# A change to a kernel

A Trainium2 kernel in raw Bass for eight cores. Each change is traced through the code before it is run; then its result is given, and at the end why.

## The inputs

From the reference program:

~~~python
kernel_name = 'mk_sandwich_d1_jaxref_4096_1839da'
def setup_inputs(seed: int = 0):
    np.random.seed(seed)
    _w = jnp.asarray
    def _L0_attn_setup():
        import math
        import jax, jax.numpy as jnp
        import numpy as np
        NUM_HEADS = 32
        HIDDEN = 4096
        HEAD_DIM = HIDDEN // NUM_HEADS
        NEG_INF = -1e+30
        def _alibi_slopes(n: int) -> jnp.ndarray:
            cp2 = 2 ** math.floor(math.log2(n))
            base = 2.0 ** (-2.0 ** (-(math.log2(cp2) - 3)))
            slopes = base ** np.arange(1, cp2 + 1, dtype=np.float64)
            if cp2 != n:
                extra_base = 2.0 ** (-2.0 ** (-(math.log2(2 * cp2) - 3)))
                rem = min(cp2, n - cp2)
                extra = extra_base ** np.arange(1, 1 + 2 * rem, 2, dtype=np.float64)
                slopes = np.concatenate([slopes, extra])
            return jnp.asarray(slopes, dtype=jnp.float32)
        key = jax.random.key(seed)
        k1, k2, k3 = jax.random.split(key, 3)
        B, S = (2, 2048)
        hidden_states = jax.random.normal(k1, (B, S, HIDDEN), dtype=jnp.float32)
        Wqkv = jax.random.normal(k2, (HIDDEN, NUM_HEADS * HEAD_DIM + 2 * HEAD_DIM), dtype=jnp.float32) * 0.02
        Wo = jax.random.normal(k3, (HIDDEN, HIDDEN), dtype=jnp.float32) * 0.02
        return {'hidden_states': hidden_states, 'Wqkv': Wqkv, 'Wo': Wo}
    _L0_attn_in = _L0_attn_setup()
    def _L0_ffn_setup():
        import jax, jax.numpy as jnp
        import numpy as np
        import math
        D = 4096
        TOKENS = (4, 2048)
        P = 0.8
        def conn_dense(kernel, x):
            w = jnp.where(kernel, jnp.asarray(1.0, x.dtype), jnp.asarray(-1.0, x.dtype))
            return x @ w
        def ei_dense(x, kernel, scale, p):
            in_dim = x.shape[-1]
            ne = round(in_dim * p)
            x_exc = x[..., :ne]
            x_inh = x[..., ne:]
            xx = jnp.concatenate([x_exc, -p / (1.0 - p) * x_inh], axis=-1)
            return scale * conn_dense(kernel, xx)
        key = jax.random.key(seed)
        ks = jax.random.split(key, 4)
        x = jax.random.normal(ks[0], (*TOKENS, D), dtype=jnp.float32)
        k0 = jax.random.bernoulli(ks[1], 0.5, (D, D))
        k1 = jax.random.bernoulli(ks[2], 0.5, (D, D))
        k2 = jax.random.bernoulli(ks[3], 0.5, (D, D))
        s = jnp.asarray(1.0 / math.sqrt(D), dtype=jnp.float32)
        return {'x': x, 'k0': k0, 's0': s, 'k1': k1, 's1': s, 'k2': k2, 's2': s}
    _L0_ffn_in = _L0_ffn_setup()
    _d = {
        "L0_attn_hidden_states": _L0_attn_in["hidden_states"],
        "L0_attn_Wqkv": _L0_attn_in["Wqkv"],
        "L0_attn_Wo": _L0_attn_in["Wo"],
        "L0_ffn_k0": _L0_ffn_in["k0"],
        "L0_ffn_s0": _L0_ffn_in["s0"],
        "L0_ffn_k1": _L0_ffn_in["k1"],
        "L0_ffn_s1": _L0_ffn_in["s1"],
        "L0_ffn_k2": _L0_ffn_in["k2"],
        "L0_ffn_s2": _L0_ffn_in["s2"],
    }
    _x0 = _d["L0_attn_hidden_states"]
    _d["L0_attn_hidden_states"] = jax.random.normal(jax.random.fold_in(jax.random.key(seed), 1), (8, 2048, 4096), dtype=_x0.dtype)
    del _x0
    return _d
~~~

## The kernel

This version passes the check below. Parts that the changes do not touch are left out, as marked.

~~~python
import math
import contextlib
import numpy as np
import ml_dtypes
import concourse.bass as bass
import concourse.mybir as mybir
from concourse.bass_utils import run_bass_kernel_spmd
F32 = mybir.dt.float32
BF16 = mybir.dt.bfloat16
U8 = mybir.dt.uint8
U32 = mybir.dt.uint32
F8 = mybir.dt.float8e4
AF = mybir.ActivationFunctionType
ALU = mybir.AluOpType
D = 4096
# ... lines 16 to 32 left out
KIB = 512
GA, GB, QO = 0, 56 * KIB, 112 * KIB
XN = 56 * KIB
G0 = 80 * KIB
Y0 = (40 * KIB, 48 * KIB, 88 * KIB, 96 * KIB)
RAW = (32 * KIB, 36 * KIB, 71 * KIB, 75 * KIB)
CODE = tuple((40 + 4 * n) * KIB for n in range(4))
MADE = tuple((56 + 5 * n) * KIB for n in range(3))
HP = 28 * KIB
SLOT = 4 * KIB
# ... lines 43 to 48 stand in the diff
SLOPES = _slopes()
def _tier(h):
    if h < 4:
# ... lines 52 to 88 left out
LN_AT = {("wo", 0): (0, 1), ("qkv", 1): (1, 0), ("wo", 1): (0, 2),
# ... lines 90 to 97 left out
LN_ORDER = {0: (0, 1, 2, 3), 1: (0, 2, 1, 3), 2: (0, 1, 2, 3)}
BASE, EVAB, QB, JB = {}, {}, {}, {}
_n = _ea = _q = _j3 = 0
for _st in ORDER:
    BASE[_st], EVAB[_st], QB[_st], JB[_st] = _n, _ea, _q, _j3
# ... lines 103 to 110 left out
XUSE = [(0, 0, tl) for tl in range(4)]
# ... lines 112 to 121 left out
X_POOL = ([(1, 3, tl) for tl in LN_ORDER[1]]
          + [(2, 2, tl) for tl in range(4)] + [(2, 3, tl) for tl in range(4)])
def x_queue(use):
    return 1 if use in X_POOL else 0
def x_count(use, kind=None):
    same = [x for x in XUSE[4:] if x_queue(x) == x_queue(use)
            and kind in (None, x[0])]
    return same.index(use) + 1
# ... lines 130 to 154 left out
def zrow(kind, i, tl):
    return 4 * LNI[kind, i] + LN_ORDER[kind].index(tl)
# ... lines 157 to 166 left out
N_UNITS = 96
# ... lines 168 to 191 left out
def t_slots(stage):
    if stage[0] == "wo":
        if stage in LN2_AT:
            return [15 + 5 * n for n in range(4)], [13 + 5 * n for n in range(4)]
        return [6 + 6 * n for n in range(4)], [4 + 6 * n for n in range(4)]
    if stage[0] == "qkv":
        return [7 + 7 * n for n in range(4)], [5 + 7 * n for n in range(4)]
    return [6 + 6 * n for n in range(4)], [4 + 6 * n for n in range(4)]
def build_program():
# ... lines 201 to 203 left out
    wo_h = nc.dram_tensor("wo", [32, 128, D], F32, kind="ExternalInput").ap()
    k_h = [nc.dram_tensor(f"k{n}", [32, 128, D], U8, kind="ExternalInput").ap()
# ... lines 206 to 214 left out
    w8_h = [nc.dram_tensor(f"w8_{n}", [112, 128, 2048], U8, kind="Internal").ap()
            for n in range(3)]
    wqb_h = nc.dram_tensor("wqb", [34, 128, D], BF16, kind="Internal").ap()
    wob_h = nc.dram_tensor("wob", [32, 128, D], BF16, kind="Internal").ap()
# ... lines 219 to 222 left out
    big = sbt("big", [128, 144 * KIB], BF16)
# ... lines 224 to 226 left out
    xf = sbt("xf", [128, D], F32)
# ... lines 228 to 244 left out
    c1 = sbt("c1", [128, 4, 4], F32)
    bnf = sbt("bnf", [128, 4, 8, 6], F32)
    mvf = sbt("mvf", [128, 4, 2], F32)
    rsf = sbt("rsf", [128, 4], F32)
    rss = sbt("rss", [128, 4], F32)
    cc = sbt("cc", [128, 4], F32)
    cm = sbt("cm", [128, 4], F32)
# ... lines 252 to 255 left out
    def sem(name):
        return ctx.enter_context(nc.semaphore(name))
# ... lines 258 to 261 left out
    sPc = sem("sPc")
# ... lines 263 to 279 left out
    sTr = sem("sTr")
    sTev = sem("sTev")
    sXL = [[sem("sXLS0"), sem("sXLS1")], [sem("sXLP0"), sem("sXLP1")]]
# ... lines 283 to 285 left out
    sO2 = sem("sO2")
    sOUT = [[sem("sOUTS0"), sem("sOUTS1")], [sem("sOUTP0"), sem("sOUTP1")]]
    sWB = [sem(f"sWB{n}") for n in range(NS)]
    sRaw = [sem(f"sRaw{n}") for n in range(4)]
    sCode = sem("sCode")
    sUsed = sem("sUsed")
    sMade = sem("sMade")
    sCSt = [sem(f"sCSt{n}") for n in range(4)]
    sMSt = [sem(f"sMSt{n}") for n in range(3)]
    sE0 = sem("sE0")
    sE1 = sem("sE1")
    sY0 = sem("sY0")
# ... lines 298 to 303 stand in the diff
    AN = tmp[:, 2304:2816].bitcast(BF16).rearrange("p (a t n) -> p a t n", a=2, t=4)
    def piece(n):
        return ring[:, (n % NS) * 1024:(n % NS) * 1024 + 1024]
# ... lines 307 to 310 left out
    def qf(h):
        return big[:, QO + h * TB:QO + (h + 1) * TB]
    def xn_moving(c):
        return big[:, XN:XN + 4 * D].rearrange("p (t f) -> p t f", t=4)[
            :, :, c * 128:(c + 1) * 128]
    def xn_tile(tl, c):
        lo = XN + tl * D + c * 128
# ... lines 318 to 321 left out
    def op_tile(base, slot, hp, c):
        lo = base + hp * HP + slot * SLOT + c * 128
        return big[:, lo:lo + 128]
    def op_half(base, slot, hp):
        lo = base + hp * HP + slot * SLOT
        return big[:, lo:lo + SLOT]
    def ytm(i, tl, lo, hi):
        return big[:, y_off(i, tl) + lo:y_off(i, tl) + hi]
    def y3tm(i, tl, lo, hi):
        return big[:, y3_off(i, tl) + lo:y3_off(i, tl) + hi]
    def zn(kind, i, tl):
        lo = ZNO[tl % 2] if kind == 0 else y_off(i, tl)
        return big[:, lo:lo + D]
    def t_dst(kind, i, tl, r):
        if kind == 0:
            lo = XN + tl * D + r * 1024
        elif i == 0:
            lo = tl * D + r * 1024
        else:
            slot = (0, 3)[tl // 2] if r < 2 else (1, 2)[tl // 2]
            lo = h_base(i) + (tl % 2) * HP + slot * SLOT + (r % 2) * 1024
# ... lines 343 to 350 stand in the diff
    def code(u):
        return big[:, CODE[u % 4]:CODE[u % 4] + 4 * KIB].bitcast(U32)
    def code8(u):
        return big[:, CODE[u % 4]:CODE[u % 4] + 4 * KIB].bitcast(F8)
    def made(u):
        return big[:, MADE[u % 3]:MADE[u % 3] + 5 * KIB].bitcast(U32)
    def x0_moving(c):
        return big[:, 0:4 * D].rearrange("p (t f) -> p t f", t=4)[
            :, :, c * 128:(c + 1) * 128]
    def chunk0(base, c):
        return big[:, base + c * TB:base + (c + 1) * TB]
# ... lines 362 to 369 left out
    class Once:
# ... lines 371 to 373 left out
        def wait_ge(self, s, v):
            if v > self.seen.get(id(s), 0):
                self.seen[id(s)] = v
                self.e.wait_ge(s, v)
    def w8_unit(u, lo, hi):
        n, uu = u // 32, u % 32
        if n < 2:
            rows = w8_h[n][(uu // 2) * 7:(uu // 2) * 7 + 7]
        else:
            rows = w8_h[n].rearrange("(j k q) p f -> j k q p f", j=4, k=7)[
# ... lines 384 to 389 stand in the diff
                    in_=code(u)[:, 0:512].bitcast(U8).rearrange(
                        "p (k f) -> p k f", k=2)).then_inc(sCSt[u % 4], 16)
    def made_store(e, u):
        e.wait_ge(sMade, u + 1)
        e.dma_start(out=w8_unit(u, 0, 5),
                    in_=made(u).bitcast(U8).rearrange("p (k f) -> p k f", k=5)
                    ).then_inc(sMSt[u % 3], 16)
    def all_stored(e):
        for n in range(4):
            e.wait_ge(sCSt[n], 16 * (N_UNITS // 4))
        for n in range(3):
            e.wait_ge(sMSt[n], 16 * (N_UNITS // 3))
# ... lines 402 to 405 left out
    def x_load(e, use):
        kind, i, tl = use
        u = XI[use]
        r0 = i * TB + tl * 128
        src = x1_h if kind == 2 else x_h
        for hf in range(2):
            before = XUSE[u - 1]
            if before[0] < 2:
# ... lines 414 to 425 stand in the diff
        kind, i, tl = use
        r0 = i * TB + tl * 128
        for hf in range(2):
            if kind == 1:
                e.wait_ge(sX1, 2 * N1[use] + hf + 1)
                e.dma_start(out=x1_h[r0:r0 + 128, hf * 2048:(hf + 1) * 2048],
                            in_=xf[:, hf * 2048:(hf + 1) * 2048]
                            ).then_inc(sX1S[x_queue(use)][hf], 16)
# ... lines 434 to 440 stand in the diff
            @blk.sync
            def _(sy):
                for dst, src in ((idt[:], id_h), (onr[:], onr_h),
                                 (tri[:], tri_h), (cs[:], cs_h), (eb[:], eb_h),
                                 (sv1[:], sv_h)):
                    sy.dma_start(out=dst, in_=src).then_inc(sCon, 16)
# ... lines 447 to 462 left out
        with nc.Block() as blk:
            @blk.gpsimd
            def _(gp):
                gw = Once(gp)
                def ring_load(stage):
                    kind, i = stage
                    for m in range(NPIECES[stage]):
                        n = BASE[stage] + m
# ... lines 471 to 473 left out
                        else:
                            src = (wob_h if i else wo_h)[p]
                        if n >= NS:
                            gw.wait_ge(sPc, n - NS + 1)
                            if n - NS < BACK:
                                gp.wait_ge(sWB[n % NS], 16 * back_count(n - NS))
                        gp.dma_start(out=piece(n), in_=src[:, q * 1024:(q + 1) * 1024]
                                     ).then_inc(sW[1][n % NS], 16)
                ring_load(("qkv", 0))
# ... lines 483 to 507 stand in the diff
                    gp.wait_ge(sOUT[1][hf], 16 * 8)
            @blk.sync
            def _(sy):
                sw = Once(sy)
                def ring_load(stage):
                    kind, i = stage
                    layer = FFN.index(kind)
                    for m in range(112):
                        n = BASE[stage] + m
                        sw.wait_ge(sPc, n - NS + 1)
# ... lines 518 to 523 left out
                def write_back(stage, p):
                    dst = wqb_h[QKV_ORDER[p]]
                    for q in range(4):
                        n = BASE[stage] + 4 * p + q
                        sy.wait_ge(sW[1][n % NS], 16 * LAND[n][1])
                        sy.dma_start(out=dst[:, q * 1024:(q + 1) * 1024],
                                     in_=piece(n)).then_inc(sWB[n % NS], 16)
                for tl in range(4):
                    for hf in range(2):
                        sy.dma_start(
                            out=row((0, 0, tl))[:, hf * 2048:(hf + 1) * 2048],
                            in_=x_h[tl * 128:tl * 128 + 128,
                                    hf * 2048:(hf + 1) * 2048]
                            ).then_inc(sRow[tl], 16)
                for p in range(34):
                    write_back(("qkv", 0), p)
                    if p == 5:
                        x_load(sy, (0, 1, 0))
                for tl in range(1, 4):
                    x_load(sy, (0, 1, tl))
                x_load(sy, (1, 0, LN_ORDER[1][0]))
                for n, tl in enumerate(LN_ORDER[1]):
# ... lines 546 to 555 stand in the diff
                        x_load(sy, (2, 0, 0))
                x_store(sy, (2, 0, 0))
                all_stored(sy)
                for stage in ORDER[6:]:
# ... lines 560 to 564 left out
                    if stage in LN_AT:
                        k, li = LN_AT[stage]
                        uses += [(k, li, tl) for tl in LN_ORDER[k]]
                    for use in uses:
                        if use not in X_POOL and use != (2, 0, 0):
# ... lines 570 to 572 left out
            def _(t):
# ... lines 574 to 611 left out
                def att(i, j):
# ... lines 613 to 624 left out
                    bank(S0 + g % 2)
                    t.matmul(pb[S0 + g % 2][:, 0:wd],
                             KT[:, kt * 128:(kt + 1) * 128],
# ... lines 628 to 638 stand in the diff
                            m = t.transpose(pt[b][:, c, :],
                                            src[:, (r * 8 + c) * 128:
# ... lines 641 to 652 stand in the diff
                        b = p % 2
                        bank(b)
                        if p == 1:
                            for q in range(4):
                                landed(BASE[stage] + 4 * p + q)
                            for tl in range(4):
                                for c in range(32):
                                    n = BASE[stage] + 4 * p + c // 8
# ... lines 661 to 665 left out
                                    if tl == 3 and c % 8 == 7:
                                        m.then_inc(sPc, 1)
                        else:
                            out = pb[b][:, :].rearrange("p (t n) -> p t n", t=4)
                            for c in range(32):
                                n = BASE[stage] + 4 * p + c // 8
# ... lines 672 to 676 left out
                                             start=(c == 0), stop=(c == 31))
                                if c % 8 == 7:
                                    m.then_inc(sPc, 1)
# ... lines 680 to 689 stand in the diff
                        for g in range(4):
                            p = 4 * s + g
                            if s == 0:
                                tw.wait_ge(sATv, i * NH + 8 * (g + 1))
                            for tl in range(4):
# ... lines 695 to 697 left out
                                for ii in range(8):
                                    c = g * 8 + ii
                                    n = BASE[stage] + 4 * p + ii // 2
# ... lines 701 to 705 left out
                                        piece(n)[:, (ii % 2) * 512:(ii % 2 + 1) * 512],
                                        start=(c == 0), stop=(c == 31))
                                    if tl == 3 and ii % 2 == 1:
# ... lines 709 to 715 stand in the diff
                    if k == 0 and c == 0:
                        tw.wait_ge(sOp, 3 * (q0 + 12) + 3)
                    if k == 0 and c > 12:
# ... lines 719 to 725 left out
                def hidden(stage, src, q0, due, ai, off):
                    for p in range(16):
                        q = QB[stage] + p
                        a, b, g = (ROT[(q + x) % 3] for x in range(3))
                        for k in range(7):
# ... lines 731 to 739 left out
                            for c in range(16):
# ... lines 741 to 748 left out
                                if c == 15:
                                    m.then_inc(sPc, 1)
# ... lines 751 to 760 left out
                def plain_hidden(layer, src, due, ai):
                    for p in range(16):
                        for o in range(2):
# ... lines 764 to 766 left out
                            for x in range(32):
# ... lines 768 to 780 left out
                                if o == 1 and x % 16 == 15:
                                    m.then_inc(sUsed, 1)
# ... lines 783 to 788 left out
                def plain_last():
                    for j in range(4):
                        for kq in range(8):
                            u = 64 + 8 * j + kq
                            tw.wait_ge(sCode, u + 1)
                            for b in range(8):
# ... lines 795 to 809 left out
                                if b == 7:
                                    m.then_inc(sUsed, 1)
# ... lines 812 to 815 left out
                def last(i, src, q0):
                    stage = ("f3", i)
                    for j in range(4):
                        jj = JB[stage] + j
                        grp = [G3[(jj + x) % 3] for x in range(3)]
                        for k in range(7):
# ... lines 822 to 825 left out
                            for q4 in range(4):
                                n = BASE[stage] + 28 * j + 4 * k + q4
                                landed(n)
                                for r in range(2):
                                    if q4 == 0 and k == 3:
                                        tw.wait_ge(sM23, 2 * jj + r + 1)
                                    if q4 == 0 and k > 3:
                                        tw.wait_ge(sV3, 12 * jj + 2 * (k - 4) + r + 1)
                                    for ii in range(4):
                                        c = 4 * q4 + ii
                                        if j == 0 and r == 0:
                                            ready(stage, k, c, q0)
                                        m = t.matmul(
                                            pb[bks[r]][:, :],
                                            op_tile(src, SLOT_OF[k], r, c),
                                            piece8(n)[:, ii * 512:(ii + 1) * 512],
                                            start=(c == 0 and k in (0, 1, 2, 6)),
# ... lines 843 to 852 stand in the diff
                for stage in ORDER:
                    kind, i = stage
                    if kind == "qkv":
# ... lines 856 to 860 left out
                    elif stage == ("f1", 0):
                        tw.wait_ge(sTev, 4 * (zrow(1, 0, 3) + 1))
# ... lines 863 to 865 left out
                    elif stage == ("f3", 0):
# ... lines 867 to 879 left out
            def _(v):
                vw = Once(v)
                def codes(u):
                    vw.wait_ge(sRaw[u % 4], 16 * (u // 4 + 1))
                    if u == 0:
                        vw.wait_ge(sTr, 4 * (zrow(1, 0, 3) + 1))
                    if u >= 4:
                        vw.wait_ge(sUsed, u - 3)
                        vw.wait_ge(sCSt[u % 4], 16 * (u // 4))
# ... lines 889 to 891 left out
                def unit_sums(u):
# ... lines 893 to 895 left out
                    if u == 0:
                        vw.wait_ge(sPc, BASE["f1", 0])
                    if u >= 3:
                        vw.wait_ge(sMSt[u % 3], 16 * (u // 3))
# ... lines 900 to 920 left out
                    v.scalar_tensor_tensor(o5[:, 2:4, :], o5[:, 2:4, :], 6,
                                           r4[:, 2:4, :],
                                           ALU.logical_shift_left, ALU.bitwise_xor
                                           ).then_inc(sMade, 1)
# ... lines 925 to 931 left out
                def plain_out(tile):
                    layer, p = tile // 32, tile % 32 // 2
                    vw.wait_ge(sUsed, 2 * (tile // 2) + 2)
# ... lines 935 to 943 left out
                def plain_stats(j, b):
                    vw.wait_ge(sY0, 8 * j + b + 1)
# ... lines 946 to 956 left out
                def normalise(use):
                    kind, i, tl = use
                    L = zrow(*use)
                    vw.wait_ge(sRs, RQ["x", kind, i, tl] + 1)
                    if L > 1:
                        vw.wait_ge(sTr, 4 * (L - 1))
# ... lines 963 to 965 left out
                def landed_row(use):
                    if XI[use] < 4:
                        vw.wait_ge(sRow[use[2]], 32)
                    else:
                        for hf in range(2):
                            vw.wait_ge(sXL[x_queue(use)][hf], 16 * x_count(use))
# ... lines 972 to 987 left out
                def ln1(i):
                    vw.wait_ge(sRs, RQ["y", i] + 1)
                    v.scalar_tensor_tensor(c1[:, i, :], mvy[:, :, 0], -1.0,
                                           rsy[:, :], ALU.mult, ALU.mult)
                    for n, tl in enumerate(LN_ORDER[1]):
                        use = (1, i, tl)
                        landed_row(use)
                        for hf in range(2):
                            lo, hi = hf * 2048, (hf + 1) * 2048
                            v.scalar_tensor_tensor(
                                xf[:, lo:hi], ytm(i, tl, lo, hi),
                                rsy[:, tl:tl + 1], xf[:, lo:hi],
                                ALU.mult, ALU.add).then_inc(sX1, 1)
# ... lines 1001 to 1006 left out
                        if n == 2 and i > 0:
                            vw.wait_ge(sTev, 4 * (zrow(1, i, 2) + 1))
                            sums(i, 0)
                            yield
                    if i > 0:
                        vw.wait_ge(sTev, 4 * (zrow(1, i, 3) + 1))
                        sums(i, 1)
                        yield
                def ln2(i):
                    vw.wait_ge(sRs, RQ["f", i] + 1)
                    v.tensor_scalar(rss[:, :], rsf[:, :], svec[:, 2:3], None, ALU.mult)
                    v.drain()
# ... lines 1019 to 1035 stand in the diff
                                            ).then_inc(sO2, 1)
                            yield
                def att_side(i, j):
                    steps = att_steps(i)
                    n = len(steps)
                    if j < n:
                        h, kt = steps[j]
                        g = ATT_BASE[i] + j
                        if kt >= 4 * i:
                            vw.wait_ge(sST, g + 1)
                            v.tensor_tensor(pb[S0 + g % 2][:, 0:128],
                                            pb[S0 + g % 2][:, 0:128],
                                            tri[:], ALU.add).then_inc(sMSK, 1)
                    if 2 <= j < n + 2 and steps[j - 2][1] in (4 * i + 1, 4 * i + 3):
# ... lines 1050 to 1052 left out
                        vw.wait_ge(sPV, ATT_BASE[i] + j - 1)
                        if hh >= 2:
                            vw.wait_ge(sAT, hh - 1)
# ... lines 1056 to 1063 left out
                    if 6 <= j < n + 6 and steps[j - 6][1] == 4 * i + 3:
                        h = steps[j - 6][0]
                        vw.wait_ge(sAT, i * NH + h + 1)
# ... lines 1067 to 1069 left out
                def hidden(stage, dst, p, k):
# ... lines 1071 to 1079 left out
                    vw.wait_ge(sPc, BASE[stage] + 7 * p + k + 1)
                    if k == 1:
                        vw.wait_ge(sM2, q + 1)
                        v.tensor_tensor(e, half(b), e, ALU.add).then_inc(sVd, 1)
                    if k == 2:
                        vw.wait_ge(sVd, 6 * q + 1)
# ... lines 1086 to 1090 left out
                    if k == 4:
                        vw.wait_ge(sVd, 6 * q + 3)
# ... lines 1093 to 1097 left out
                    if k == 5:
                        v.tensor_tensor(tt, half(g), f, ALU.add).then_inc(sVd, 1)
# ... lines 1100 to 1103 left out
                    if k == 6:
                        v.tensor_tensor(c22, half(a), e2, ALU.add).then_inc(sVd, 1)
# ... lines 1106 to 1119 left out
                def last(i, j, k):
# ... lines 1121 to 1124 left out
                    lo, hi = j * 512, j * 512 + 512
                    if k == 0:
                        return
                    vw.wait_ge(sPc, BASE[stage] + 28 * j + 4 * k + 4)
                    for r in range(2):
                        ps = pb[bks[r]][:, :]
                        e, e2, f = (t512(n, r) for n in range(3))
                        if k == 1:
                            vw.wait_ge(sM23, 2 * jj + r + 1)
                            v.tensor_tensor(e, ps, e, ALU.add).then_inc(sV3, 1)
                        if k == 2:
                            vw.wait_ge(sV3, 12 * jj + r + 1)
                            v.tensor_tensor(e2, ps, e, ALU.subtract).then_inc(sV3, 1)
                        if k == 3:
                            v.tensor_tensor(f, ps, e, ALU.subtract)
                            v.tensor_copy(y3tm(i, r, 2048 + lo, 2048 + hi), ps
                                          ).then_inc(sV3, 1)
                        if k == 4:
                            vw.wait_ge(sV3, 12 * jj + 2 + r + 1)
                            v.tensor_tensor(e2, ps, e2, ALU.add)
                            v.tensor_copy(y3tm(i, 2 + r, lo, hi), ps).then_inc(sV3, 1)
                        if k == 5:
                            vw.wait_ge(sV3, 12 * jj + 4 + r + 1)
                            v.tensor_tensor(y3tm(i, r, lo, hi), ps, f, ALU.add
                                            ).then_inc(sV3, 1)
                        if k == 6:
# ... lines 1151 to 1162 stand in the diff
                        v.bn_stats(bny[:, tl, s, :],
                                   ytm(stage[1], tl, s * 512, (s + 1) * 512))
                def whole_stats(st, mv):
# ... lines 1166 to 1187 left out
                            tile = t if kind == "f1" else 32 + t
# ... lines 1189 to 1255 left out
            def _(s):
                sw = Once(s)
                def rstd(key, var, dst):
                    sw.wait_ge(sMv, RQ[key] + 1)
# ... lines 1260 to 1263 left out
                    else:
                        s.activation(lnx[:, 0:n], var, AF.Ln, bias=cst[:, 0:1])
# ... lines 1266 to 1268 left out
                def rstd_row(kind, i, tl):
                    L = zrow(kind, i, tl)
                    rstd(("x", kind, i, tl), mvx[:, L % 2, 1:2],
                         rsx[:, L % 2:L % 2 + 1])
                def t_evac(kind, i, tl):
                    L = zrow(kind, i, tl)
                    for r in range(4):
                        sw.wait_ge(sTr, 4 * L + r + 1)
# ... lines 1277 to 1290 stand in the diff
                    qs, wd, subs = _subtiles(h, i, kt)
                    g = ATT_BASE[i] + j
                    sw.wait_ge(sST, g + 1)
                    if kt >= 4 * i:
                        sw.wait_ge(sMSK, diag_count(i) + 4 * h + kt - 4 * i + 1)
                    if g >= 4:
                        sw.wait_ge(sPV, g - 3)
                    for off, w, delta in subs:
                        col = EB_COLS[h, delta]
                        m = s.activation(PT[:, g % 4, off:off + w],
                                         pb[S0 + g % 2][:, off:off + w],
                                         AF.Exp, bias=eb[:, col:col + 1], scale=SCALE)
                    m.then_inc(sEXP, 1)
                def plain_out(tile):
                    layer, p = tile // 32, tile % 32 // 2
                    sw.wait_ge(sHalf, tile // 2 + 1)
# ... lines 1307 to 1309 left out
                for tl in range(4):
                    rstd_row(0, 0, tl)
                    t_evac(0, 0, tl)
                due, ai = {}, None
                for stage in ORDER:
                    kind, i = stage
                    if kind == "qkv":
                        due = att_due(0) if i == 0 else {}
                        for p in range(34):
# ... lines 1319 to 1324 stand in the diff
                                m = s.activation(KT[:, i * TB:(i + 1) * TB],
                                                 ps[:, :], AF.Identity)
                            elif p == 1:
                                m = s.activation(
                                    Vb[:, 4 * i:4 * i + 4, 0:128],
                                    ps[:, :].rearrange("p (a b) -> p a b", b=128),
                                    AF.Identity)
                            else:
                                m = s.activation(qf(p - 2), ps[:, :], AF.Identity)
# ... lines 1334 to 1336 left out
                            beside(stage, p)
# ... lines 1338 to 1343 left out
                            tile = t if kind == "f1" else 32 + t
# ... lines 1345 to 1350 left out
                    elif kind == "f3" and i == 0:
                        for j in range(4):
                            for b in range(8):
                                if b < 7:
                                    sw.wait_ge(sL0, 7 * j + b + 1)
                                else:
                                    sw.wait_ge(sUsed, 64 + 8 * j + 8)
                                o, tl = b // 4, b % 4
                                lo = (4 * o + j) * 512
                                s.activation(y3tm(0, tl, lo, lo + 512), pb[b][:, :],
                                             AF.Identity).then_inc(sY0, 1)
                        all_stored(s)
                    elif kind in ("f1", "f2"):
# ... lines 1364 to 1368 left out
                        off = 0 if kind == "f1" else 112
                        for m in range(112):
                            for e in range(4):
                                for j in due.get((off + m, e), []):
                                    if j < len(att_steps(ai)):
                                        exps(ai, j)
                            if m % 7 == 0:
                                q = QB[stage] + m // 7
                                sw.wait_ge(sPc, BASE[stage] + m + 1)
                                s.activation(t256(0), half(ROT[q % 3]), AF.Identity
                                             ).then_inc(sM2, 1)
                    elif kind == "wo":
# ... lines 1381 to 1386 stand in the diff
                                        b = (4 * sl + tl) % 6
                                        s.activation(
                                            ytm(i, tl, sl * 512, sl * 512 + 512),
                                            pb[b][:, :], AF.Identity).then_inc(sEvA, 1)
                                if p == 0 and stage in LN2_AT:
                                    rstd(("f", LN2_AT[stage]), mvf[:, :, 1], rsf[:, :])
                                beside(stage, p)
                    else:
                        for m in range(28):
                            if m % 7 == 0:
                                jj = JB[stage] + m // 7
                                sw.wait_ge(sPc, BASE[stage] + 4 * m + 4)
                                sw.wait_ge(sVd, 6 * QB["f2", i] + 96)
                                for r in range(2):
                                    s.activation(t512(0, r), pb[G3[jj % 3][r]][:, :],
# ... lines 1402 to 1409 stand in the diff
    onesrow = np.ones((1, 128), dtype=np.float32)
    pp = np.arange(128)
    tri = np.where(pp[:, None] > pp[None, :], np.float32(NEG),
# ... lines 1413 to 1416 left out
def _by_features(w):
    nf = w.shape[1] // 128
    return np.ascontiguousarray(
        w.reshape(32, 128, nf, 128).transpose(2, 1, 0, 3)).reshape(nf, 128, D)
def _by_slices(w):
    return np.ascontiguousarray(
        w.reshape(4, 8, 128, 8, 512).transpose(3, 0, 2, 1, 4)).reshape(32, 128, D)
# ... lines 1424 to 1452 left out
~~~

## The check

Each version is built for the chip and then run in the instruction-level simulator with its race detector on. The run must end, and the outputs must be finite and agree with the reference within bounds. A version can fail by a data race, a semaphore race, a deadlock, NaN or inf, wrong values, a read of memory that it has not written, or a refusal by the build. The simulator fills memory that was never written with NaN and refuses most reads of bytes that still belong to an earlier tile.

## Change 1, to the kernel above

~~~diff
--- before.py
+++ after.py
@@ -43,6 +43,7 @@
 SLOT_OF = (0, 2, 4, 1, 3, 6, 5)
 ZNO = (GA, GA + 28 * KIB)
 ROW_AT = (None, QO, QO + 16 * KIB, GA + 8 * KIB)
+END_AT = (None, QO, QO + 16 * KIB, GA + 32 * KIB)
 def _slopes():
     base = 2.0 ** (-2.0 ** (-(math.log2(32) - 3)))
     return [float(np.float32(base ** (h + 1))) for h in range(NH)]
@@ -298,6 +299,7 @@
     sL0 = sem("sL0")
     sCpO = sem("sCpO")
     sHalf = sem("sHalf")
+    sTail = sem("sTail")
     ring8 = ring[:, :].bitcast(F8)
     ringu = ring[:, :].bitcast(U8)
     PT = tmp[:, 1280:2304].bitcast(BF16).rearrange("p (a n) -> p a n", a=4)
@@ -343,8 +345,9 @@
         return big[:, lo:lo + 1024]
     def row(use):
         kind, i, tl = use
-        if (kind, i) == (0, 0) and tl:
-            return big[:, ROW_AT[tl]:ROW_AT[tl] + 2 * D].bitcast(F32)
+        if (kind, i) in ((0, 0), (2, 3)) and tl:
+            lo = (ROW_AT if kind == 0 else END_AT)[tl]
+            return big[:, lo:lo + 2 * D].bitcast(F32)
         return xf[:, :]
     def raw(u):
         return big[:, RAW[u % 4]:RAW[u % 4] + 4 * KIB].bitcast(U32)
@@ -384,6 +387,15 @@
                 uu // 8, :, (uu % 8) // 2]
         at = (uu % 2) * 1024
         return rows[lo:hi, :, at:at + 1024].rearrange("k p f -> p k f")
+    def raw_load(e, u):
+        if u == 0:
+            e.wait_ge(sTr, 4 * (zrow(0, 1, 3) + 1))
+        if u == 2:
+            e.wait_ge(sPc, BASE["f1", 0])
+        if u >= 4:
+            e.wait_ge(sMade, u - 3)
+        e.dma_start(out=raw(u).bitcast(U8), in_=k_h[u // 32][u % 32]
+                    ).then_inc(sRaw[u % 4], 16)
     def code_store(e, u):
         e.wait_ge(sCode, u + 1)
         e.dma_start(out=w8_unit(u, 5, 7),
@@ -414,12 +426,12 @@
                 e.wait_ge(sZN, zrow(*before) + 1)
             if before[0] == 1:
                 e.wait_ge(sX1S[x_queue(before)][hf], 16 * x_count(before, 1))
-            if before[0] == 2:
+            if before[0] == 2 and before[1] < 3:
                 e.wait_ge(sOUT[x_queue(before)][hf], 16 * x_count(before, 2))
             if kind == 2:
                 spill = (1, i, tl)
                 e.wait_ge(sX1S[x_queue(spill)][hf], 16 * x_count(spill, 1))
-            e.dma_start(out=xf[:, hf * 2048:(hf + 1) * 2048],
+            e.dma_start(out=row(use)[:, hf * 2048:(hf + 1) * 2048],
                         in_=src[r0:r0 + 128, hf * 2048:(hf + 1) * 2048]
                         ).then_inc(sXL[x_queue(use)][hf], 16)
     def x_store(e, use):
@@ -434,7 +446,7 @@
             if kind == 2:
                 e.wait_ge(sO2, 2 * N2[use] + hf + 1)
                 e.dma_start(out=out_h[r0:r0 + 128, hf * 2048:(hf + 1) * 2048],
-                            in_=xf[:, hf * 2048:(hf + 1) * 2048]
+                            in_=row(use)[:, hf * 2048:(hf + 1) * 2048]
                             ).then_inc(sOUT[x_queue(use)][hf], 16)
     with ctx:
         with nc.Block() as blk:
@@ -483,25 +495,23 @@
                 ring_load(("wo", 0))
                 written_back(gp, BACK)
                 ring_load(("qkv", 1))
-                gp.wait_ge(sTr, 4 * (zrow(0, 1, 3) + 1))
-                for u in range(N_UNITS):
-                    if u == 2:
-                        gw.wait_ge(sPc, BASE["f1", 0])
-                    if u >= 4:
-                        gp.wait_ge(sMade, u - 3)
-                    gp.dma_start(out=raw(u).bitcast(U8), in_=k_h[u // 32][u % 32]
-                                 ).then_inc(sRaw[u % 4], 16)
-                    if u % 3 == 2:
-                        gp.dma_start(out=wob_h[u // 3], in_=wo_h[u // 3]
-                                     ).then_inc(sCpO, 16)
+                for c in range(32):
+                    gw.wait_ge(sUsed, 2 * c + 1 if c < 30 else 60)
+                    gp.dma_start(out=wob_h[c], in_=wo_h[c]).then_inc(sCpO, 16)
                 gp.wait_ge(sCpO, 16 * 32)
                 ring_load(("wo", 1))
                 ring_load(("qkv", 2))
                 ring_load(("wo", 2))
                 ring_load(("qkv", 3))
                 ring_load(("wo", 3))
-                for use in X_POOL:
+                for use in X_POOL[:8]:
                     x_load(gp, use)
+                    x_store(gp, use)
+                for use in X_POOL[8:]:
+                    if use == (2, 3, 3):
+                        gw.wait_ge(sPc, BASE["f3", 3])
+                    x_load(gp, use)
+                for use in X_POOL[8:]:
                     x_store(gp, use)
                 for hf in range(2):
                     gp.wait_ge(sOUT[0][hf], 16 * 8)
@@ -546,10 +556,17 @@
                     x_store(sy, (1, 0, tl))
                     if n < 3:
                         x_load(sy, (1, 0, LN_ORDER[1][n + 1]))
+                    if n == 2:
+                        raw_load(sy, 0)
+                        raw_load(sy, 1)
+                raw_load(sy, 2)
+                raw_load(sy, 3)
                 code_store(sy, 0)
                 code_store(sy, 1)
                 for u in range(N_UNITS):
                     made_store(sy, u)
+                    if u + 4 < N_UNITS:
+                        raw_load(sy, u + 4)
                     if u + 2 < N_UNITS:
                         code_store(sy, u + 2)
                     if u == N_UNITS - 12:
@@ -628,11 +645,11 @@
                              qf(h)[:, qs:TB],
                              start=True, stop=True).then_inc(sST, 1)
                     free[S0 + g % 2] = (sEXP, g + 1)
-                def transposes(kind, i, tl):
+                def transposes(kind, i, tl, quarters=range(4)):
                     L = zrow(kind, i, tl)
                     tw.wait_ge(sZN, L + 1)
                     src = zn(kind, i, tl)
-                    for r in range(4):
+                    for r in quarters:
                         b = T0 + r % 2
                         bank(b)
                         for c in range(8):
@@ -641,12 +658,12 @@
                                                 (r * 8 + c + 1) * 128], idt[:])
                         m.then_inc(sTr, 1)
                         free[b] = (sTev, 4 * L + r + 1)
-                def beside(stage, p):
+                def beside(stage, p, r):
                     if stage in LN_AT:
                         kind, i = LN_AT[stage]
                         for n, slot in enumerate(t_slots(stage)[0]):
                             if slot == p:
-                                transposes(kind, i, LN_ORDER[kind][n])
+                                transposes(kind, i, LN_ORDER[kind][n], (r,))
                 def qkv(i, due):
                     stage = ("qkv", i)
                     for p in range(34):
@@ -680,10 +697,11 @@
                                 if c % 4 == 3 and c < 31:
                                     for j in due.get((p, c // 4), []):
                                         att(0, j)
+                                if c % 8 == 7:
+                                    beside(stage, p, c // 8)
                         for j in due.get((p, 7), []):
                             att(0, j)
                         free[b] = (sEvA, EVAB[stage] + p + 1)
-                        beside(stage, p)
                 def wo(i):
                     stage = ("wo", i)
                     for s in range(8):
@@ -709,7 +727,7 @@
                                         m.then_inc(sPc, 1)
                                 if g == 3:
                                     free[b] = (sEvA, EVAB[stage] + 4 * s + tl + 1)
-                            beside(stage, p)
+                                beside(stage, p, tl)
                 def ready(stage, k, c, q0):
                     if q0 is None:
                         return
@@ -843,10 +861,10 @@
                                             stop=(c == 15),
                                             skip_group_check=True)
                                 m.then_inc(sPc, 1)
+                                beside(stage, 7 * j + k, q4)
                             if k > 3:
                                 for r in range(2):
                                     free[bks[r]] = (sV3, 12 * jj + 2 * (k - 1) + r + 1)
-                            beside(stage, 7 * j + k)
                 for tl in range(4):
                     transposes(0, 0, tl)
                 due, ai = {}, None
@@ -1019,17 +1037,23 @@
                     v.scalar_tensor_tensor(cm[:, :], mvf[:, :, 0], -1.0,
                                            rss[:, :], ALU.mult, ALU.mult)
                     v.drain()
-                    v.tensor_tensor(cc[:, :], cm[:, :], c1[:, i, :], ALU.add)
+                    m = v.tensor_tensor(cc[:, :], cm[:, :], c1[:, i, :], ALU.add)
+                    if i == 3:
+                        m.then_inc(sTail, 1)
                     v.drain()
                     for tl in range(4):
                         use = (2, i, tl)
                         for hf in range(2):
                             vw.wait_ge(sXL[x_queue(use)][hf], 16 * x_count(use))
                             lo, hi = hf * 2048, (hf + 1) * 2048
-                            v.scalar_tensor_tensor(
-                                xf[:, lo:hi], y3tm(i, tl, lo, hi),
-                                rss[:, tl:tl + 1], xf[:, lo:hi],
+                            part = row(use)[:, lo:hi]
+                            m = v.scalar_tensor_tensor(
+                                part, y3tm(i, tl, lo, hi),
+                                rss[:, tl:tl + 1], part,
                                 ALU.mult, ALU.add)
+                            if i == 3:
+                                m.then_inc(sTail, 1)
+                                continue
                             v.drain()
                             v.tensor_scalar(xf[:, lo:hi], xf[:, lo:hi],
                                             cc[:, tl:tl + 1], None, ALU.add
@@ -1151,12 +1175,13 @@
                             vw.wait_ge(sV3, 12 * jj + 6 + r + 1)
                             v.tensor_tensor(y3tm(i, 2 + r, 2048 + lo, 2048 + hi),
                                             ps, e2, ALU.add).then_inc(sV3, 1)
-                    if k == 6:
+                    done = {3: ((0, 4 + j), (1, 4 + j)), 4: ((2, j), (3, j)),
+                            5: ((0, j), (1, j)), 6: ((2, 4 + j), (3, 4 + j))}.get(k, ())
+                    if done:
                         v.drain()
-                        for tl in range(4):
-                            for s in (j, 4 + j):
-                                v.bn_stats(bnf[:, tl, s, :],
-                                           y3tm(i, tl, s * 512, (s + 1) * 512))
+                    for tl, s in done:
+                        v.bn_stats(bnf[:, tl, s, :],
+                                   y3tm(i, tl, s * 512, (s + 1) * 512))
                 def slice_stats(stage, s):
                     for tl in range(4):
                         vw.wait_ge(sEvA, EVAB[stage] + 4 * s + tl + 1)
@@ -1277,14 +1302,17 @@
                         s.activation(
                             t_dst(kind, i, tl, r).rearrange("p (c n) -> p c n", n=128),
                             pt[T0 + r % 2][:, :, :], AF.Identity).then_inc(sTev, 1)
+                def turned(stage, p):
+                    if stage in LN_AT:
+                        kind, i = LN_AT[stage]
+                        for n, tl in enumerate(LN_ORDER[kind]):
+                            if t_slots(stage)[0][n] == p:
+                                t_evac(kind, i, tl)
                 def beside(stage, p):
                     if stage in LN_AT:
                         kind, i = LN_AT[stage]
-                        slots, rows = t_slots(stage)
                         for n, tl in enumerate(LN_ORDER[kind]):
-                            if slots[n] == p:
-                                t_evac(kind, i, tl)
-                            if rows[n] == p:
+                            if t_slots(stage)[1][n] == p:
                                 rstd_row(kind, i, tl)
                 def exps(i, j):
                     h, kt = att_steps(i)[j]
@@ -1319,6 +1347,7 @@
                             for e in range(8):
                                 for j in due.get((p, e), []):
                                     exps(0, j)
+                            turned(stage, p)
                             sw.wait_ge(sPc, BASE[stage] + 4 * p + 4)
                             ps = pb[p % 2]
                             if p == 0:
@@ -1381,6 +1410,7 @@
                         for sl in range(8):
                             for g in range(4):
                                 p = 4 * sl + g
+                                turned(stage, p)
                                 if g == 3:
                                     sw.wait_ge(sPc, BASE[stage] + 4 * p + 4)
                                     for tl in range(4):
@@ -1402,8 +1432,16 @@
                                                  AF.Identity).then_inc(sM23, 1)
                             if m == 0 and stage == ("f3", 2):
                                 rstd(("y", 3), mvy[:, :, 1], rsy[:, :])
+                            turned(stage, m)
                             beside(stage, m)
                 rstd(("f", 3), mvf[:, :, 1], rsf[:, :])
+                sw.wait_ge(sTail, 1)
+                for tl in range(4):
+                    for hf in range(2):
+                        part = row((2, 3, tl))[:, hf * 2048:(hf + 1) * 2048]
+                        sw.wait_ge(sTail, 2 + 2 * tl + hf)
+                        s.activation(part, part, AF.Identity, bias=cc[:, tl:tl + 1]
+                                     ).then_inc(sO2, 1)
     return nc
 def _consts():
     ident = np.eye(128, dtype=ml_dtypes.bfloat16)
~~~

### Trace

1. The hunks, in diff order.
- `END_AT`: new offsets in `big` of 112, 128 and 32 KiB, 16 KiB per row.
- `sTail`: new semaphore.
- `row(use)`: (2,3,1..3) now live in `big`, and (2,3,0) stays in `xf`.
- `raw_load`: new helper on `sTr`, `sPc`, `sMade`, `sRaw`.
- `x_load`/`x_store`: they address `row(use)`, and the `sOUT` wait is skipped when the preceding use is (2,3,*).
- gpsimd: the raw loads leave; the `wob_h` copies are gated on `sUsed`; the four (2,3) loads are issued before the four stores.
- sync: raw loads enter around `code_store`/`made_store`.
- TensorE: transposes are split into quarters inside pieces (banks T0, T0+1).
- VectorE: `ln2(3)` hands its last add to ScalarE; `bn_stats` is spread over k=3..6.
- ScalarE: `turned` precedes the piece waits; a new tail loop increments `sO2`.

2. Raw loads on sync. Can the queue lock? Units 0 to 3 are issued first. Unit 0 waits for `sTr` of row (0,1,3), transposed in wo 0. Unit 2 waits for `sPc >= BASE["f1", 0]`, after the last (1,0) store has been issued, so qkv 1 owes nothing to what follows. At u=0 the loop does `made_store(0)` (sMade 1), then `raw_load(4)` (sMade 1, already met), then `code_store(2)` (sCode 3). At u=50: sMade 51, raw 54 on the same value, sCode 53. At u=91, raw 95 is the last; u=92..95 load nothing. `codes(u)` needs sCSt of unit u-4, issued earlier. No cycle appears in the printed waits. One slot of `sRaw[u % 4]` has a single load in flight, because unit u waits for unit u-4 to be made.

3. The gpsimd copies. `sUsed` gets 32 increments for each plain hidden layer and 32 in the last, 96 in all. The copies ask for 1, 3, ..., 59, then 60 twice, all reachable. `sCpO` is waited on only at its total 512, which is unambiguous. The `wob_h` reads come after that wait.

4. Quarter transposes. Do they disturb an open accumulation? They write `pt[T0 + r % 2]`, a bank pair separate from the piece's own banks, so by the Trainium skill's PSUM page their clearing of bits stays in their own bank. Quarter 2 waits in `bank(b)` for sTev 4L+1. ScalarE must evacuate quarter 0 before the piece ends, and `turned(stage, p)` stands ahead of `sw.wait_ge(sPc, BASE[stage] + 4 * p + 4)`. In f3 the slots 6, 12, 18, 24 are not multiples of 7, so no whole-piece wait stands in front there. In wo, slot 15 has g=3, and `turned` is before that wait as well.

5. Could VectorE then be late with `sZN`? A transpose now stands inside a piece whose completion VectorE may await. VectorE's stage loop that places `normalise` is left out. The row statistics come two slots earlier, so no printed line closes a cycle, and none is claimed.

6. `bn_stats`. k=3 writes rows 0,1 at 2048+lo, and `done` reads segments 4+j of rows 0,1. k=4 writes rows 2,3 at lo: segments j. k=5: rows 0,1 at lo. k=6: rows 2,3 at 2048+lo. All 32 segments are covered once, after `v.drain()`. This closes.

7. Where the end rows land. Rows 1 and 2 take 112 to 144 KiB, the query region. gpsimd reaches them after `x_store` of (2,2,*), and (2,3,0) waits `sOUT[1][hf]` at 16*4. Row 3 takes 32 to 48 KiB after `gw.wait_ge(sPc, BASE["f3", 3])`, when every f2 matmul is complete. Whether `y3_off(3, tl)` or `h_base(3)` avoids these bytes rests on left-out lines, so no fault is asserted here.

8. ScalarE tail. `sTail` becomes 1 with `cc`, then 2+2*tl+hf after each `scalar_tensor_tensor`; row 0 half 0 gives 2, row 3 half 1 gives 9. ScalarE waits for those exact values, so both `cc` and `part` are ordered. The operands are fp32 in SBUF with a [128,1] bias, legal for an activation. `sO2` passes from VectorE to ScalarE, and every VectorE increment precedes `sTail` 1. The stores' intermediate `sO2` waits see one in-order engine from there. `continue` skips the yield, which matters for nothing printed.

9. Store completions. The four (2,3) stores share `sOUT[1][hf]` and can be in flight together, but the only remaining wait is `gp.wait_ge(sOUT[1][hf], 16 * 8)`, the full total for eight pool outputs. Closed.

10. Load completions. Which loads can be in flight on `sXL[1][hf]`? The pool queue's uses are (1,3)x4, (2,2)x4, (2,3)x4, so `x_count` gives (2,3,0) → 9, (2,3,1) → 10, (2,3,2) → 11, (2,3,3) → 12. VectorE waits `sXL[x_queue(use)][hf], 16 * x_count(use)`: 144, 160, 176, 192.
Before the change each load was followed by its own store, and the next load waited `sOUT` for it, so one load per half was outstanding.
Now `for use in X_POOL[8:]` runs `x_load` four times in a row. For (2,3,1), `before` is (2,3,0): the `sOUT` wait is skipped by `before[1] < 3`. The remaining waits are on `sX1S`, for spills already stored. Nothing waits for (2,3,0) to land.

11. Does anything else order them? They share the gpsimd queue. The Trainium skill's DMA page says DMAs on one queue are not ordered in completion, that 16 engines each post +1, and that two DMAs in flight sharing one semaphore let a threshold pass before the first has landed. For half 0, the value is 128 before this group. The wait for 144 can be met by, say, 10 increments from (2,3,0) and 6 from (2,3,1), while `xf` is still partly stale. The (2,3,3) load's `sPc` wait orders it after f2, not after the other loads' landing. VectorE reaches the wait late, after f3 of block 3, but time is not an ordering; no semaphore tells VectorE or gpsimd that (2,3,0) is complete. Only 192 is unambiguous, and it is the last one awaited. The suspicion is not closed.

12. Weighing. The raw loads, copies, statistics and ScalarE tail hold on the printed lines. The row placement and the position of `normalise` depend on unseen lines. The definite fault is `sXL[1][hf]`: waits at 144, 160 and 176 that increments of different outstanding loads can meet. In values the data would probably be there in time, so the forecast is that the race detector reports a semaphore race on `sXL` for the (2,3) rows.

Verdict before the run: it fails with a semaphore race (chance of passing: 17 in 100).

### Result

The version failed with a semaphore race.

~~~text
SemaphoreRace: DVE (I-51454) waits for semaphore $145 sXLP0 >= 144, which can be met by Pool (I-2480) (incremented it to 144) and also by Pool (I-2494) (incremented it to 192): on hardware the wait may pass after either.
~~~

## Trying a fix

Steps 10 and 11 found this fault. sXLP0 is `sXL[1][0]`; 144 is VectorE's wait for (2, 3, 0), and 192 the total after (2, 3, 3), all issued unwaited by Pool. Each row needs its own count: `sRow[tl]` stands at 32, otherwise idle by then. Half 1 has the same slip.

~~~diff
--- before.py
+++ after.py
@@ -434,5 +434,6 @@
             e.dma_start(out=row(use)[:, hf * 2048:(hf + 1) * 2048],
                         in_=src[r0:r0 + 128, hf * 2048:(hf + 1) * 2048]
-                        ).then_inc(sXL[x_queue(use)][hf], 16)
+                        ).then_inc(sRow[tl] if (kind, i) == (2, 3)
+                                   else sXL[x_queue(use)][hf], 16)
     def x_store(e, use):
         kind, i, tl = use
@@ -1045,5 +1046,8 @@
                         use = (2, i, tl)
                         for hf in range(2):
-                            vw.wait_ge(sXL[x_queue(use)][hf], 16 * x_count(use))
+                            if i == 3:
+                                vw.wait_ge(sRow[tl], 64)
+                            else:
+                                vw.wait_ge(sXL[x_queue(use)][hf], 16 * x_count(use))
                             lo, hi = hf * 2048, (hf + 1) * 2048
                             part = row(use)[:, lo:hi]
~~~

Each `sRow[tl]` gains 32 from the first block's loads and 32 from both halves of (2, 3, tl), so 64 is its full total and no other row can meet the wait. The early waits at 32 precede these loads through the `sX1` and `sO2` chains. All loads are issued before the stores, so awaiting both halves adds no cycle. The remaining risk is `END_AT`: row 3's bytes depend on left-out offsets, and a race there may have been hidden. Chance of passing: 82 in 100.

The patched version stopped with an error in the simulator.

~~~text
RuntimeError: Attempt to update semaphore #147 sRow0 in software dma but it must start at 0 and instead its value is 32
~~~

### A second try, on top of the first

The run shows that the patch fell short, not that the cause was wrong. `sRow0` (#147) is first raised by sync's loads, to 32, and Pool's load of (2, 3, 0) then increments it, while a semaphore that a software DMA updates must start at 0. `sXL[1][hf]` has only Pool as its writer and meets that rule. Per half it stands at 128 after the loads of (1, 3) and (2, 2), each of which VectorE awaits alone. Four more loads add 64. The waits at 144, 160 and 176 are the ambiguous ones; 192 needs all four. So the loads return to `sXL`, and `ln2(3)` waits for the count of (2, 3, 3) before any row. All four loads are issued before the first store, and only the left-out semaphore total would make new semaphores uncertain.

~~~diff
--- before.py
+++ after.py
@@ -434,6 +434,5 @@
             e.dma_start(out=row(use)[:, hf * 2048:(hf + 1) * 2048],
                         in_=src[r0:r0 + 128, hf * 2048:(hf + 1) * 2048]
-                        ).then_inc(sRow[tl] if (kind, i) == (2, 3)
-                                   else sXL[x_queue(use)][hf], 16)
+                        ).then_inc(sXL[x_queue(use)][hf], 16)
     def x_store(e, use):
         kind, i, tl = use
@@ -1046,8 +1045,7 @@
                         use = (2, i, tl)
                         for hf in range(2):
-                            if i == 3:
-                                vw.wait_ge(sRow[tl], 64)
-                            else:
-                                vw.wait_ge(sXL[x_queue(use)][hf], 16 * x_count(use))
+                            last_in = (2, 3, 3) if i == 3 else use
+                            vw.wait_ge(sXL[x_queue(use)][hf],
+                                       16 * x_count(last_in))
                             lo, hi = hf * 2048, (hf + 1) * 2048
                             part = row(use)[:, lo:hi]
~~~

The message gives 192 as the count after (2, 3, 3), which matches 16 times 12, so only all loads of a half can meet the wait. The loads wait for earlier stores and for `BASE["f3", 3]`, never for an end-row store, so no cycle opens. Pool alone still raises `sXL[1]`, from 0. What stays open is the placement of row 3 over left-out offsets, a fault that both stops could have hidden. Chance of passing: 85 in 100.

The patched version passed the check.

The run confirms that each half's wait for the full `sXL[1][hf]` total passes the check and that no fault was hidden behind it; the patched version was not run on a chip. The patch cures the fault with more order than needed: row (2,3,0) now also waits for (2,3,3), so the overlap of the first rows' adds with later landings is given up. Corrections: "all issued unwaited by Pool" is false, since (2,3,0) waits for `sOUT` and (2,3,3) for `sPc`; what is missing is a wait for an earlier end row's landing. "Each row needs its own count" is too strict, since one wait for the shared final total also removes the race. The first try took an idle `sRow[tl]` as usable, and its "The remaining risk" overlooked the rule that stopped it.

## Why change 1 failed

Before the change, each pool load was followed by its own store, and each of the loads (2,3,1) to (2,3,3) waited on `sOUT` for the store of the row before it. That store came after VectorE's wait for its row, so the later increments of `sXL[1][hf]` were ordered after the waits at 144, 160 and 176. The change issues the four loads ahead of their stores, with the `sOUT` wait skipped by the condition `before[1] < 3`; together these took that protection from (2,3,1) to (2,3,3).

The deciding rule is in the message and the Trainium skill's DMA page: a DMA's increments come from up to 16 engines finishing independently, and two DMAs in flight on one semaphore can satisfy a threshold early. A chip could therefore read stale parts of a row; no chip run was made.

The first try met a second rule, stated by its message and by the same page's advice to dedicate a semaphore that is 0 at first DMA use: a count that sync's loads had raised cannot be carried on by Pool's software DMAs. `sXL[1][hf]` was Pool's from the start, and its final total requires the increments of every load on it.

The trace in hindsight. Steps 10 and 11 decided it, and the run of the patched version bears out step 11's remark that the final total is the unambiguous one. Step 7's `sOUT` count of 16*4 holds: `x_count(before, 2)` counts only pool uses of kind 2, and (2,2,3) is the fourth; the later rows inherit that wait by queue order. Step 10 names `sOUT` as the wait of every next pool load before the change, which is too broad: behind a (1,3) row `x_load` waits on `sX1S`. For the end rows it is right. Step 5 and the placement in step 7 rested on left-out lines; the patched version, which leaves both alone, passed, which settles them for the simulator only. Step 9's shared `sOUT` total also stays in the patched version. The trace had no occasion to ask which engine's DMAs may share a semaphore; the first try did.

To carry over. When loads that were each followed by a store and a completion wait are issued back to back, check every intermediate wait on their shared DMA semaphore. Such a wait is safe only if each increment that it does not count is ordered after the wait, or after the increments that it counts. Where neither holds, wait for the final total or give each load in flight its own semaphore. A semaphore chosen for a software DMA must also be at 0 when such a DMA first uses it.
